# A change to a kernel

A Trainium2 kernel in Tile for eight cores. Each change is traced through the code before it is run; then its result is given, and at the end why.

## The inputs

From the reference program:

~~~python
kernel_name = 'mk_sandwich_d1_jaxref_r4_866f90'
~~~

The reference program's inputs, by name, type and shape, before any split over the cores:

~~~text
L0_attn_hidden_states: bfloat16 [8, 512, 512]
L0_attn_q_w: bfloat16 [512, 512]
L0_attn_q_b: bfloat16 [512]
L0_attn_k_w: bfloat16 [32, 512]
L0_attn_k_b: bfloat16 [32]
L0_attn_v_w: bfloat16 [32, 512]
L0_attn_v_b: bfloat16 [32]
L0_attn_o_w: bfloat16 [512, 512]
L0_attn_o_b: bfloat16 [512]
L0_ffn_router_weight: bfloat16 [8, 512]
L0_ffn_gate_up_proj: bfloat16 [8, 704, 512]
L0_ffn_down_proj: bfloat16 [8, 512, 352]
L0_ffn_sh_gate_w: bfloat16 [1408, 512]
L0_ffn_sh_up_w: bfloat16 [1408, 512]
L0_ffn_sh_down_w: bfloat16 [512, 1408]
L0_ffn_shared_gate_w: bfloat16 [1, 512]
~~~

## The kernel

This version passes the check below.

~~~python
import concourse.bass as bass
import concourse.tile as tile
from concourse import mybir
from concourse.libnrt import (
    PhysicalAddress,
    get_dma_mask_from_physical,
    logical_to_physical_core_id,
)
from concourse.masks import make_identity
FP = mybir.dt.float32
BF = mybir.dt.bfloat16
HF = mybir.dt.float16
I32 = mybir.dt.int32
U32 = mybir.dt.uint32
AF = mybir.ActivationFunctionType
OP = mybir.AluOpType
AX = mybir.AxisListType
ET = mybir.EngineType
GROUPS = [list(range(8))]
EPS = 1e-5
E_G1 = 256 + 704 + 704
E_G2 = 4 * 704
E_G3 = 3 * 512
E_G4 = 11 * 64
WARM = 12
FILL = 34
NT = 15
def input_shard_spec():
    cores = ("core_a", "core_b", "hbm")
    return {
        "L0_attn_hidden_states": (cores, None, None),
        "L0_attn_o_w": (cores, None),
        "L0_ffn_gate_up_proj": (cores, None, None),
        "L0_ffn_down_proj": (cores, None, None),
        "L0_ffn_sh_gate_w": (cores, None),
        "L0_ffn_sh_up_w": (cores, None),
        "L0_ffn_sh_down_w": (cores, None),
    }
SC = 64.0 / 9.0
def rstd_scaled(nc, pool, ve, n):
    y0 = pool.tile([128, n], I32, name="rs_y")
    nc.vector.tensor_scalar(y0[:], ve.bitcast(I32), -0.5, 1597463007.0, op0=OP.mult, op1=OP.add)
    y = y0[:].bitcast(FP)
    a = pool.tile([128, n], FP, name="rs_a")
    nc.vector.tensor_tensor(a[:], ve, y, op=OP.mult)
    t = pool.tile([128, n], FP, name="rs_t")
    nc.vector.tensor_tensor(t[:], a[:], y, op=OP.mult)
    w = pool.tile([128, n], FP, name="rs_w")
    nc.vector.scalar_tensor_tensor(w[:], t[:], -10.0 / 3.0, t[:], op0=OP.add, op1=OP.mult)
    r = pool.tile([128, n], FP, name="rs_r")
    nc.vector.scalar_tensor_tensor(r[:], w[:], 5.0, y, op0=OP.add, op1=OP.mult)
    return r[:]
def rstd(nc, pool, var, n):
    ve = pool.tile([128, n], FP, name="rs_v")
    nc.vector.tensor_scalar(ve[:], var, EPS, SC, op0=OP.add, op1=OP.mult)
    return rstd_scaled(nc, pool, ve[:], n)
def neg_mul(nc, pool, mean, rs, n):
    nb = pool.tile([128, n], FP, name="rs_b")
    nc.vector.scalar_tensor_tensor(nb[:], mean, -1.0, rs, op0=OP.mult, op1=OP.mult)
    return nb[:]
def sums_rstd(nc, pool, sm_, sq_, n):
    q = pool.tile([128, n], FP, name="mo_q")
    nc.vector.scalar_tensor_tensor(q[:], sm_, -SC / 512.0 / 512.0, sm_, op0=OP.mult, op1=OP.mult)
    mean = pool.tile([128, n], FP, name="mo_m")
    nc.vector.tensor_scalar(mean[:], sm_, 1.0 / 512.0, None, op0=OP.mult)
    v0 = pool.tile([128, n], FP, name="mo_v")
    nc.vector.scalar_tensor_tensor(v0[:], sq_, SC / 512.0, q[:], op0=OP.mult, op1=OP.add)
    ve = pool.tile([128, n], FP, name="mo_e")
    nc.vector.tensor_scalar(ve[:], v0[:], 0.0, EPS * SC, op0=OP.max, op1=OP.add)
    return mean[:], rstd_scaled(nc, pool, ve[:], n)
def kernel(tc: tile.TileContext, ins: dict, outs: list) -> None:
    nc = tc.nc
    out = outs[0]
    x_d = ins["L0_attn_hidden_states"]
    is0 = nc.sync.partition_id() == 0
    from contextlib import ExitStack
    with ExitStack() as es:
        P = lambda **k: es.enter_context(tc.tile_pool(**k))
        cst = P(name="cst", bufs=1)
        sm = P(name="sm", bufs=4)
        row0 = cst.tile([128, 128], BF, name="row0")
        nc.vector.memset(row0[:], 0.0)
        nc.vector.memset(row0[0:1, :], 1.0)
        ob = cst.tile([128, 512], BF, name="ob")
        nc.vector.memset(ob[:], 0.0)
        ident = cst.tile([128, 128], BF, name="ident")
        make_identity(nc, ident[:])
        x_sb = cst.tile([128, 4, 512], BF, name="x_sb")
        for t in range(2):
            nc.sync.dma_start(x_sb[:, 2 * t : 2 * t + 2, :], x_d[0, 256 * t : 256 * t + 256, :].rearrange("(t p) d -> p t d", p=128))
        rcv = P(name="rcv", bufs=1)
        g1 = rcv.tile([128, 8, E_G1], BF, name="g1")
        g2 = rcv.tile([128, 8, E_G2], BF, name="g2")
        g3 = rcv.tile([128, 8, E_G3], BF, name="g3")
        g4 = rcv.tile([128, 8, E_G4], BF, name="g4")
        act = P(name="act", bufs=1)
        as_ = ExitStack()
        A = lambda **k: as_.enter_context(tc.tile_pool(**k))
        raw = A(name="raw", bufs=1)
        qw = raw.tile([128, 4, 512], BF, name="qw")
        nc.sync.dma_start(qw[:], ins["L0_attn_q_w"].rearrange("(o p) d -> p o d", p=128))
        kvw = raw.tile([32, 2, 512], BF, name="kvw")
        nc.sync.dma_start(kvw[:, 0, :], ins["L0_attn_k_w"][:, :])
        nc.sync.dma_start(kvw[:, 1, :], ins["L0_attn_v_w"][:, :])
        kb4 = cst.tile([128, 1], BF, name="kb4")
        for j in range(4):
            nc.gpsimd.dma_start(kb4[32 * j : 32 * j + 32, :], ins["L0_attn_k_b"].rearrange("(p o) -> p o", o=1))
        qb = cst.tile([128, 4], BF, name="qb")
        with nc.allow_non_contiguous_dma(reason="bias"):
            nc.gpsimd.dma_start(qb[:], ins["L0_attn_q_b"].rearrange("(c p) -> p c", p=128))
        vb = cst.tile([128, 32], BF, name="vb")
        nc.gpsimd.dma_start(vb[:], ins["L0_attn_v_b"].rearrange("(o d) -> o d", o=1).broadcast_to([128, 32]))
        ow = raw.tile([64, 512], BF, name="ow")
        nc.sync.dma_start(ow[:], ins["L0_attn_o_w"][:, :])
        sg1 = raw.tile([128, 2, 512], BF, name="sg1")
        sg2 = raw.tile([48, 2, 512], BF, name="sg2")
        for i, n in enumerate(["L0_ffn_sh_gate_w", "L0_ffn_sh_up_w"]):
            nc.sync.dma_start(sg1[:, i, :], ins[n][0:128, :])
            nc.sync.dma_start(sg2[:, i, :], ins[n][128:176, :])
        ge1 = raw.tile([128, 5, 512], BF, name="ge1")
        ge2 = raw.tile([64, 512], BF, name="ge2")
        nc.sync.dma_start(ge1[:], ins["L0_ffn_gate_up_proj"][0, 0:640, :].rearrange("(b p) d -> p b d", p=128))
        nc.sync.dma_start(ge2[:], ins["L0_ffn_gate_up_proj"][0, 640:704, :])
        de = raw.tile([128, 4, 352], BF, name="de")
        nc.sync.dma_start(de[:], ins["L0_ffn_down_proj"][0].rearrange("(b p) i -> p b i", p=128))
        sd = raw.tile([64, 1408], BF, name="sd")
        nc.sync.dma_start(sd[:], ins["L0_ffn_sh_down_w"][:, :])
        nc.sync.dma_start(ob[0:1, :], ins["L0_attn_o_b"].rearrange("(o d) -> o d", o=1))
        rw = raw.tile([16, 512], BF, name="rw")
        nc.sync.dma_start(rw[0:8, :], ins["L0_ffn_router_weight"][:, :])
        nc.sync.dma_start(rw[8:9, :], ins["L0_ffn_shared_gate_w"][:, :])
        identh = cst.tile([128, 128], HF, name="identh")
        nc.vector.tensor_copy(identh[:], ident[:])
        tri = cst.tile([128, 128], BF, name="tri")
        nc.gpsimd.memset(tri[:], 1.0)
        nc.gpsimd.affine_select(out=tri[:], in_=tri[:], compare_op=OP.is_ge, fill=0.0, base=0,
                                pattern=[[1, 128]], channel_multiplier=-1)
        triS = cst.tile([128, 128], BF, name="triS")
        nc.gpsimd.memset(triS[:], 1.0)
        nc.gpsimd.affine_select(out=triS[:], in_=triS[:], compare_op=OP.is_ge, fill=0.0, base=-1,
                                pattern=[[1, 128]], channel_multiplier=-1)
        ones128 = cst.tile([128, 128], BF, name="ones128")
        nc.vector.memset(ones128[:], 1.0)
        mbase = cst.tile([8, 40], BF, name="mbase")
        nc.gpsimd.memset(mbase[:, 0:32], 128.0)
        nc.gpsimd.memset(mbase[:, 32:40], 1.0)
        nc.gpsimd.affine_select(out=mbase[:, 0:32], in_=mbase[:, 0:32], compare_op=OP.is_ge, fill=0.0, base=-1,
                                pattern=[[0, 4], [1, 8]], channel_multiplier=-1)
        nc.gpsimd.affine_select(out=mbase[:, 32:40], in_=mbase[:, 32:40], compare_op=OP.is_ge, fill=0.0, base=0,
                                pattern=[[1, 8]], channel_multiplier=-1)
        thr = cst.tile([8, 4], FP, name="thr")
        nc.gpsimd.iota(thr[:], pattern=[[128, 4]], base=0, channel_multiplier=0, allow_small_or_imprecise_dtypes=True)
        jio = cst.tile([1, 16], FP, name="jio")
        nc.gpsimd.iota(jio[:], pattern=[[1, 16]], base=0, channel_multiplier=0, allow_small_or_imprecise_dtypes=True)
        zero = cst.tile([128, 512], HF, name="zero")
        nc.gpsimd.memset(zero[:], 0.0)
        dr = P(name="dr", bufs=1, space=bass.MemoryType.DRAM)
        xs_d = dr.tile([NT * 128, 512], HF, name="xs_d")
        ys_d = dr.tile([NT * 128, 512], BF, name="ys_d")
        ohs = cst.tile([128, 40], BF, name="ohs")
        nc.vector.memset(ohs[:], 0.0)
        iota8 = cst.tile([128, 8], FP, name="iota8")
        nc.gpsimd.iota(iota8[:], pattern=[[1, 8]], base=0, channel_multiplier=0,
                       allow_small_or_imprecise_dtypes=True)
        snd = A(name="snd", bufs=1)
        s1 = snd.tile([128, E_G1], BF, name="s1")
        s2 = snd.tile([128, E_G2], BF, name="s2")
        s3 = snd.tile([128, E_G3], BF, name="s3")
        s4 = snd.tile([128, E_G4], BF, name="s4")
        x2 = act.tile([128, 4, 512], FP, name="x2")
        hT = act.tile([128, 4, 512], HF, name="hT")
        ev = [0]
        def evac(o, i):
            ev[0] += 1
            if ev[0] % 3 == 5:
                nc.scalar.copy(o, i)
            else:
                nc.vector.tensor_copy(o, i)
        with as_:
            pmm = A(name="pmm", bufs=3, space=bass.MemoryType.PSUM)
            wk = A(name="wk", bufs=1)
            pp = A(name="pp", bufs=2)
            p3 = A(name="p3", bufs=3)
            at_ps = ExitStack()
            pav = at_ps.enter_context(tc.tile_pool(name="pav", bufs=1, space=bass.MemoryType.PSUM))
            psc = at_ps.enter_context(tc.tile_pool(name="psc", bufs=2, space=bass.MemoryType.PSUM))
            def mmf():
                return pmm.tile([128, 512], FP, name="mm")
            def mmb(dt=BF):
                return pmm.tile([128, 1024], dt, name="mm")
            warm = mmf()
            for i in range(WARM):
                nc.tensor.matmul(warm[:], row0[:], row0[:].unsqueeze(1).broadcast_to([128, 4, 128]), start=(i == 0), stop=(i == WARM - 1))
            wkv = wk.tile([128, 4, 160], BF, name="wkv")
            ps = mmb()
            for k in range(4):
                for i in range(2):
                    nc.tensor.transpose(ps[:, k * 64 + i * 32 : k * 64 + i * 32 + 32], kvw[:, i, k * 128 : k * 128 + 128], ident[0:32, 0:32])
            psv = ps[:, 0:256].rearrange("p (k c) -> p k c", c=64)
            nc.scalar.copy(wkv[:, :, 0:128].rearrange("p k (j c) -> p k j c", c=32),
                           psv[:, :, 0:32].unsqueeze(2).broadcast_to([128, 4, 4, 32]))
            nc.scalar.copy(wkv[:, :, 128:160], psv[:, :, 32:64])
            wq = wk.tile([128, 4, 512], BF, name="wq")
            for kk in range(2):
                ps = mmb()
                for k2 in range(2):
                    k = 2 * kk + k2
                    for o in range(4):
                        nc.tensor.transpose(ps[:, k2 * 512 + o * 128 : k2 * 512 + o * 128 + 128],
                                            qw[:, o, k * 128 : k * 128 + 128], ident[:])
                nc.scalar.copy(wq[:, 2 * kk : 2 * kk + 2, :].rearrange("p a b -> p (a b)"), ps[:])
            xn = act.tile([128, 4, 512], HF, name="xn")
            xT = wk.tile([128, 4, 512], HF, name="xT")
            st = sm.tile([128, 4, 6], FP, name="st")
            mv = sm.tile([128, 4, 2], FP, name="mv")
            for t in range(4):
                nc.vector.bn_stats(out=st[:, t, :], in_=x_sb[:, t, :])
            for t in range(4):
                nc.vector.bn_aggr(out=mv[:, t, :], in_=st[:, t, :])
            rs = rstd(nc, sm, mv[:, :, 1], 4)
            for t in range(4):
                nc.vector.tensor_scalar(xn[:, t, :], x_sb[:, t, :], mv[:, t, 0:1], rs[:, t : t + 1], op0=OP.subtract, op1=OP.mult)
                ps = mmb(HF)
                for k in range(4):
                    nc.tensor.transpose(ps[:, k * 128 : k * 128 + 128], xn[:, t, k * 128 : k * 128 + 128], identh[:])
                nc.scalar.copy(xT[:, :, t * 128 : t * 128 + 128], ps[:, 0:512].rearrange("p (a b) -> p a b", b=128))
            def shard_a(k):
                ps = mmb()
                ks = slice(k * 128, k * 128 + 128)
                nc.tensor.transpose(ps[:, 0:64], ow[:, ks], ident[0:64, 0:64])
                for i in range(2):
                    b = 64 + i * 176
                    nc.tensor.transpose(ps[:, b : b + 128], sg1[:, i, ks], ident[:])
                    nc.tensor.transpose(ps[:, b + 128 : b + 176], sg2[:, i, ks], ident[0:48, 0:48])
                evac(s1[:, k * 64 : k * 64 + 64], ps[:, 0:64])
                evac(s1[:, 256:1664].rearrange("p (i k c) -> p i k c", i=2, k=4)[:, :, k, :],
                     ps[:, 64:416].rearrange("p (i c) -> p i c", i=2))
            def shard_b(k):
                ps = mmb()
                ks = slice(k * 128, k * 128 + 128)
                for b in range(5):
                    nc.tensor.transpose(ps[:, b * 128 : b * 128 + 128], ge1[:, b, ks], ident[:])
                nc.tensor.transpose(ps[:, 640:704], ge2[:, ks], ident[0:64, 0:64])
                evac(s2[:, k * 704 : k * 704 + 704], ps[:, 0:704])
            def shard_c(ci):
                c0 = (0, 128, 224)[ci]
                ps = mmb()
                for b in range(4):
                    nc.tensor.transpose(ps[:, b * 128 : b * 128 + 128], de[:, b, c0 : c0 + 128], ident[:])
                evac(s3[:, ci * 512 : ci * 512 + 512], ps[:, 0:512])
                if ci == 2:
                    nc.vector.memset(s3[0:32, 1024:1536], 0.0)
            def shard_d():
                ps = mmb()
                sdl = raw.tile([64, 3, 128], BF, name="sdl")
                for m in range(3):
                    nc.gpsimd.tensor_copy(sdl[:, m, :].rearrange("p (r c) -> p r c", c=16),
                                          sd[:].rearrange("p (r i) -> p r i", i=176)[:, :, 128 + 16 * m : 144 + 16 * m])
                for ck in range(11):
                    src = sd[:, 176 * ck : 176 * ck + 128] if ck < 8 else sdl[:, ck - 8, :]
                    nc.tensor.transpose(ps[:, ck * 64 : ck * 64 + 64], src, ident[0:64, 0:64])
                evac(s4[:], ps[:, 0:704])
            def router_w():
                ps = mmb()
                for k in range(4):
                    nc.tensor.transpose(ps[:, k * 16 : k * 16 + 9], rw[0:9, k * 128 : k * 128 + 128], ident[0:9, 0:9])
                evac(rT[:, :, 0:9], ps[:, 0:64].rearrange("p (a b) -> p a b", b=16)[:, :, 0:9])
            rT = act.tile([128, 4, 16], BF, name="rT")
            def evac_alt(o, i):
                ev[0] += 1
                if ev[0] % 2:
                    nc.scalar.copy(o, i)
                else:
                    nc.vector.tensor_copy(o, i)
            evac = evac_alt
            kT = wk.tile([128, 512], HF, name="kT")
            ps = mmf()
            for k in range(4):
                nc.tensor.matmul(ps[:], wkv[:, k, 0:128], xT[:, k, :], start=(k == 0), stop=(k == 3))
            nc.vector.tensor_scalar(kT[:], ps[:], kb4[:], None, op0=OP.add)
            qT = wk.tile([128, 4, 512], HF, name="qT")
            def qproj(hc):
                ps = mmf()
                for k in range(4):
                    nc.tensor.matmul(ps[:], wq[:, k, hc * 128 : hc * 128 + 128], xT[:, k, :], start=(k == 0), stop=(k == 3))
                nc.vector.tensor_scalar(qT[:, hc, :], ps[:], qb[:, hc : hc + 1], None, op0=OP.add)
            for k in range(2):
                shard_a(k)
            qproj(0)
            v1 = wk.tile([128, 4, 33], HF, name="v1")
            nc.gpsimd.memset(v1[:], 1.0)
            def vproj():
                ps = mmf()
                for t in range(4):
                    for k in range(4):
                        nc.tensor.matmul(ps[:, t * 32 : t * 32 + 32], xT[:, k, t * 128 : t * 128 + 128], wkv[:, k, 128:160],
                                         start=(k == 0), stop=(k == 3))
                nc.vector.tensor_tensor(v1[:, :, 0:32], ps[:, 0:128].rearrange("p (t c) -> p t c", c=32),
                                        vb[:].unsqueeze(1).broadcast_to([128, 4, 32]), op=OP.add)
            attnT = wk.tile([128, 4, 512], HF, name="attnT")
            sc = 32.0 ** -0.5
            coff = (0, 512, 1024, 896)
            def scores(hc, pr):
                pt = p3.tile([128, 2, 1280], BF, name="pt")
                for u, parts in enumerate((((0, 0),), ((1, 0), (3, 384)), ((2, 0),))):
                    ps = psc.tile([128, 2, 512], FP, name="ps_s")
                    w = 0
                    for c, o in parts:
                        n = 512 - 128 * c
                        for jj in range(2):
                            j = pr * 2 + jj
                            nc.tensor.matmul(ps[:, jj, o : o + n], kT[32 * j : 32 * j + 32, c * 128 : c * 128 + 128],
                                             qT[32 * j : 32 * j + 32, hc, c * 128 : 512], start=True, stop=True)
                        w = o + n
                    nc.scalar.activation(pt[:, :, u * 512 : u * 512 + w], ps[:, :, 0:w], AF.Exp, scale=sc)
                    for c, o in parts:
                        b = u * 512 + o
                        eng = nc.gpsimd if c < 2 else nc.vector
                        eng.tensor_tensor(pt[:, :, b : b + 128], pt[:, :, b : b + 128],
                                          tri[:].unsqueeze(1).broadcast_to([128, 2, 128]), op=OP.mult)
                return pt
            rcs = wk.tile([128, 4, 2, 4, 2], FP, name="rcs")
            pos = {}
            ats = {}
            def av(hc, pr, pt):
                po = pav.tile([128, 512], FP, name="po")
                for t in range(4):
                    for jj in range(2):
                        o = (t * 2 + jj) * 33
                        for c in range(t + 1):
                            b = coff[c] + (t - c) * 128
                            nc.tensor.matmul(po[:, o : o + 33], pt[:, jj, b : b + 128], v1[:, c, :],
                                             start=(c == 0), stop=(c == t))
                pv = po[:, 0:264].rearrange("p (t j c) -> p t j c", t=4, c=33)
                rc = rcs[:, hc, pr, :, :]
                nc.vector.reciprocal(rc, pv[:, :, :, 32])
                if pr == 0:
                    ats[hc] = pp.tile([128, 4, 128], HF, name="at")
                nc.vector.tensor_tensor(ats[hc][:, :, pr * 64 : pr * 64 + 64].rearrange("p t (j c) -> p t j c", c=32),
                                        pv[:, :, :, 0:32], rc.unsqueeze(3).broadcast_to([128, 4, 2, 32]), op=OP.mult)
            def av_out(hc):
                ps = mmb(HF)
                for t in range(4):
                    nc.tensor.transpose(ps[:, t * 128 : t * 128 + 128], ats[hc][:, t, :], identh[:])
                nc.vector.tensor_copy(attnT[:, hc, :], ps[:, 0:512])
            work = {0: [lambda: shard_a(2), lambda: shard_a(3), vproj, lambda: qproj(1)],
                    1: [lambda: shard_b(0), lambda: shard_b(1)], 2: [lambda: qproj(2), lambda: shard_b(2)],
                    3: [lambda: shard_b(3), lambda: shard_c(0)], 4: [lambda: qproj(3), lambda: shard_c(1)],
                    5: [lambda: shard_c(2)], 6: [shard_d], 7: [router_w]}
            prev = None
            for i in range(8):
                hc, pr = i // 2, i % 2
                pt = scores(hc, pr)
                evac = evac_alt if i == 0 else nc.vector.tensor_copy
                for f in work[i]:
                    f()
                if prev is not None:
                    av(*prev)
                if i in (3, 5, 7):
                    av_out(hc - 1)
                prev = (hc, pr, pt)
            av(*prev)
            av_out(3)
            with tc.collective(replica_groups=GROUPS, shared_outs=[g1[:], g2[:], g3[:], g4[:]], sems=4) as cc:
                for i, (g, s) in enumerate(((g1, s1), (g2, s2), (g3, s3), (g4, s4))):
                    inc = cc.remote_dma_broadcast_einops(g[:], s[:], remote_sem=cc.sems[i], repeat="R p f -> S p R f")
                    cc.wait_inc(cc.sems[i], inc, acquire=[g[:]])
            nc.sync.dma_start(xs_d[:, :].rearrange("(j p) d -> p j d", p=128), zero[:].unsqueeze(1).broadcast_to([128, NT, 512]))
            hn = xn
            lg = act.tile([128, 4, 16], FP, name="lg")
            sm2 = wk.tile([128, 4], FP, name="sm2")
            sq2 = wk.tile([128, 4], FP, name="sq2")
            junk = pp.tile([128, 512], BF, name="at")
            at_ps.close()
            pop = A(name="pop", bufs=1, space=bass.MemoryType.PSUM, reuse_waits="tile")
            pl_ = A(name="pl_", bufs=1, space=bass.MemoryType.PSUM, reuse_waits="tile")
            pos_ = [pop.tile([128, 512], FP, name="po%d" % t) for t in range(4)]
            for t in range(4):
                for k in range(3):
                    nc.tensor.matmul(pos_[t][:], attnT[:, k, t * 128 : t * 128 + 128], g1[:, :, k * 64 : k * 64 + 64],
                                     start=(k == 0), stop=False)
                nc.tensor.matmul(pos_[t][:], row0[:], ob[:], start=False, stop=False)
            for t in range(4):
                nc.tensor.matmul(pos_[t][:], attnT[:, 3, t * 128 : t * 128 + 128], g1[:, :, 192:256], start=False, stop=True)
            st = sm.tile([128, 2, 6], FP, name="st")
            mv = sm.tile([128, 2, 2], FP, name="mv")
            for u in range(2):
                nc.vector.bn_stats(out=st[:, u, :], in_=pos_[u][:])
            for u in range(2):
                nc.vector.bn_aggr(out=mv[:, u, :], in_=st[:, u, :])
            so = sm.tile([128, 2, 2], FP, name="so")
            for u in range(2):
                nc.scalar.activation(junk[:], pos_[2 + u][:], AF.Copy, accum_out=so[:, 0, u : u + 1])
                nc.scalar.activation(junk[:], pos_[2 + u][:], AF.Square, accum_out=so[:, 1, u : u + 1])
            for g in range(2):
                if g == 0:
                    mean, rs = mv[:, :, 0], rstd(nc, sm, mv[:, :, 1], 2)
                else:
                    mean, rs = sums_rstd(nc, sm, so[:, 0, :], so[:, 1, :], 2)
                nb = neg_mul(nc, sm, mean, rs, 2)
                for u in range(2):
                    t = 2 * g + u
                    nc.scalar.activation(x2[:, t, :], pos_[t][:], AF.Copy, scale=rs[:, u : u + 1])
                    nc.vector.scalar_tensor_tensor(x2[:, t, :], x2[:, t, :], nb[:, u : u + 1], x_sb[:, t, :], op0=OP.add, op1=OP.add,
                                                   accum_out=sm2[:, t : t + 1])
                    nc.scalar.activation(junk[:], x2[:, t, :], AF.Square, accum_out=sq2[:, t : t + 1])
            fill = pl_.tile([128, 512], FP, name="pl")
            for i in range(FILL):
                nc.tensor.matmul(fill[:], row0[:], row0[:].unsqueeze(1).broadcast_to([128, 4, 128]), start=(i == 0), stop=(i == FILL - 1))
            def logits(t):
                pl = pl_.tile([128, 512], FP, name="pl")
                for k in range(4):
                    nc.tensor.matmul(pl[:, 0:9], hT[:, k, t * 128 : t * 128 + 128], rT[:, k, 0:9], start=(k == 0), stop=(k == 3))
                nc.vector.tensor_copy(lg[:, t, 0:9], pl[:, 0:9])
            for g in range(2):
                gs = slice(2 * g, 2 * g + 2)
                mean, rs = sums_rstd(nc, sm, sm2[:, gs], sq2[:, gs], 2)
                if g == 1:
                    nb = neg_mul(nc, sm, mean, rs, 2)
                for u in range(2):
                    t = 2 * g + u
                    ts = slice(t * 128, t * 128 + 128)
                    if g == 0:
                        nc.vector.tensor_scalar(hn[:, t, :], x2[:, t, :], mean[:, u : u + 1], rs[:, u : u + 1], op0=OP.subtract, op1=OP.mult)
                    else:
                        nc.scalar.activation(hn[:, t, :], x2[:, t, :], AF.Identity, scale=rs[:, u : u + 1], bias=nb[:, u : u + 1])
                    pb = mmb(HF)
                    for k in range(4):
                        nc.tensor.transpose(pb[:, k * 128 : k * 128 + 128], hn[:, t, k * 128 : k * 128 + 128], identh[:])
                    nc.vector.tensor_copy(hT[:, :, ts], pb[:, 0:512].rearrange("p (a b) -> p a b", b=128))
                    if t > 0:
                        logits(t - 1)
            logits(3)
        pg = P(name="pg", bufs=2, space=bass.MemoryType.PSUM, reuse_waits="tile")
        py = P(name="py", bufs=2, space=bass.MemoryType.PSUM, reuse_waits="tile")
        pt_ = P(name="pt_", bufs=2, space=bass.MemoryType.PSUM, reuse_waits="tile")
        top = act.tile([128, 4, 8], FP, name="top")
        idx = act.tile([128, 4, 8], U32, name="idx")
        idf = act.tile([128, 4, 2], FP, name="idf")
        for t in range(4):
            nc.vector.max(out=top[:, t, :], in_=lg[:, t, 0:8])
        for t in range(4):
            nc.vector.max_index(out=idx[:, t, :], in_max=top[:, t, :], in_values=lg[:, t, 0:8])
        nc.vector.tensor_copy(idf[:], idx[:, :, 0:2])
        oh = act.tile([128, 2, 4, 8], FP, name="oh")
        for w in range(2):
            nc.vector.tensor_tensor(oh[:, w], iota8[:].unsqueeze(1).broadcast_to([128, 4, 8]),
                                    idf[:, :, w : w + 1].broadcast_to([128, 4, 8]), op=OP.is_equal)
        nc.vector.tensor_tensor(ohs[:, 0:32], oh[:, 0].rearrange("p a b -> p (a b)"), oh[:, 1].rearrange("p a b -> p (a b)"), op=OP.add)
        pr = py.tile([128, 512], FP, name="pyt")
        pcn = pt_.tile([128, 512], FP, name="pb")
        for t in range(4):
            nc.tensor.matmul(pcn[0:8, 0:128], ohs[:, t * 8 : t * 8 + 8], ones128[:], start=(t == 0), stop=(t == 3))
        nc.tensor.matmul(pr[:, 0:40], triS[:], ohs[:], start=True, stop=False, skip_group_check=True)
        for t in range(3):
            nc.tensor.matmul(pr[:, 8 * t + 8 : 32], ones128[:],
                             ohs[:, 8 * t : 8 * t + 8].unsqueeze(1).broadcast_to([128, 3 - t, 8]),
                             start=False, stop=False, skip_group_check=True)
        tl = act.tile([8, 4, 128], BF, name="tl")
        nc.vector.tensor_tensor(tl[:], pcn[0:8, 0:128].unsqueeze(1).broadcast_to([8, 4, 128]),
                                thr[:].unsqueeze(2).broadcast_to([8, 4, 128]), op=OP.is_gt)
        for t in range(4):
            nc.tensor.matmul(pr[:, 0:40], tl[:, t, :], mbase[:], start=False, stop=(t == 3), skip_group_check=True)
        ohp = act.tile([128, 2, 4, 8], FP, name="ohp")
        nc.vector.tensor_tensor(ohp[:].rearrange("p w t e -> p w (t e)"), oh[:].rearrange("p w t e -> p w (t e)"),
                                pr[:, 0:32].unsqueeze(1).broadcast_to([128, 2, 32]), op=OP.mult)
        slf = act.tile([128, 2, 4], FP, name="slf")
        nc.vector.tensor_reduce(slf[:], ohp[:], op=OP.add, axis=AX.X)
        slot = act.tile([128, 2, 4], U32, name="slot")
        nc.vector.tensor_copy(slot[:], slf[:])
        ej = act.tile([1, NT, 8], FP, name="ej")
        nc.vector.tensor_tensor(ej[:], jio[:, 0:NT].unsqueeze(2).broadcast_to([1, NT, 8]),
                                pr[0:1, 32:40].unsqueeze(1).broadcast_to([1, NT, 8]), op=OP.is_ge)
        ejf = act.tile([1, NT], FP, name="ejf")
        nc.vector.tensor_reduce(ejf[:], ej[:], op=OP.add, axis=AX.X)
        eji = act.tile([1, 16], I32, name="eji")
        nc.vector.tensor_scalar(eji[:, 0:NT], ejf[:], 7.0, None, op0=OP.min)
        th = act.tile([128, 2, 4], FP, name="th")
        nc.vector.tensor_tensor(th[:, 0, :], top[:, :, 0], top[:, :, 1], op=OP.subtract)
        nc.vector.tensor_copy(th[:, 1, :], lg[:, :, 8])
        nc.scalar.activation(th[:], th[:], AF.Tanh, scale=0.5)
        nc.vector.tensor_scalar(th[:], th[:], 0.5, 0.5, op0=OP.mult, op1=OP.add)
        w1 = th[:, 0, :]
        sgt = th[:, 1, :]
        w2 = act.tile([128, 4], FP, name="w2")
        nc.vector.tensor_scalar(w2[:], w1, -1.0, 1.0, op0=OP.mult, op1=OP.add)
        scat = []
        for w in range(2):
            for t in range(4):
                i = nc.gpsimd.indirect_dma_start(out=xs_d[:, :], out_offset=bass.IndirectOffsetOnAxis(ap=slot[:, w, t : t + 1], axis=0),
                                                 in_=hn[:, t, :], in_offset=None)
                for o in scat:
                    tc.declare_no_dep(i.ins, o.ins, reason="every slot index is used once")
                scat.append(i)
        ff = P(name="ff", bufs=3, reuse_waits="tile")
        fz = P(name="fz", bufs=2, reuse_waits="tile")
        fa = P(name="fa", bufs=1, reuse_waits="tile")
        dg = fa.tile([128, 2, 4, 128], HF, name="dg")
        x2h = fa.tile([128, 4, 512], HF, name="x2h")
        hs = fa.tile([128, 11, 512], BF, name="hs")
        gl = fa.tile([128, 8, 3, 128], BF, name="gl")
        for q in range(8):
            b = 256 + q * 176 + 128
            nc.gpsimd.tensor_copy(gl[:, q].rearrange("p m (r c) -> p m r c", c=16),
                                  g1[:, :, b : b + 48].rearrange("p r (m c) -> p m r c", c=16))
        for t in range(4):
            nc.gpsimd.tensor_scalar(dg[:, 0, t, :], ident[:], w1[:, t : t + 1], None, op0=OP.mult)
            nc.gpsimd.tensor_scalar(dg[:, 1, t, :], ident[:], w2[:, t : t + 1], None, op0=OP.mult)
            nc.gpsimd.tensor_copy(x2h[:, t, :], x2[:, t, :])
        xs = fa.tile([128, NT, 512], HF, name="xs")
        for j0, j1 in ((0, 2), (2, 6), (6, NT)):
            i = nc.sync.dma_start(xs[:, j0:j1, :], xs_d[j0 * 128 : j1 * 128, :].rearrange("(j p) d -> p j d", p=128))
            for o in scat:
                tc.add_manual_dep(i.ins, o.ins.name, mybir.DependencyInfo(mybir.DependencyClass.Sync, mybir.DependencyReason.DATA),
                                  reason="rows of every scatter")
        def gate_l(ck, k, up):
            b = 256 + up * 704 + k * 176
            if ck < 8:
                return g1[:, ck, b : b + 128]
            return gl[:, up * 4 + k, ck - 8, :]
        for ck in range(11):
            pgt = pg.tile([128, 512], FP, name="pgt")
            put = pg.tile([128, 512], FP, name="put")
            for k in range(4):
                nc.tensor.matmul(pgt[:], gate_l(ck, k, 0), hT[:, k, :], start=(k == 0), stop=(k == 3))
            for k in range(4):
                nc.tensor.matmul(put[:], gate_l(ck, k, 1), hT[:, k, :], start=(k == 0), stop=(k == 3))
            sl = ff.tile([128, 512], BF, name="sl")
            nc.scalar.activation(sl[:], pgt[:], AF.Silu)
            nc.vector.tensor_tensor(hs[:, ck, :], put[:], sl[:], op=OP.mult)
        eid = []
        for j in range(0, NT, 4):
            n = min(4, NT - j)
            _, v = nc.values_load_multi_w_load_instructions(eji[0:1, j : j + n], engines=[ET.PE], min_val=0, max_val=7,
                                                              skip_runtime_bounds_check_because="a count of at most 8 compares, clamped to 7")
            eid += list(v)
        def xpose(j):
            pb = pt_.tile([128, 1024], HF, name="pb")
            for k in range(4):
                nc.tensor.transpose(pb[:, k * 128 : k * 128 + 128], xs[:, j, k * 128 : k * 128 + 128], identh[:])
            xt = ff.tile([128, 4, 128], HF, name="xt")
            nc.scalar.copy(xt[:].rearrange("p a b -> p (a b)"), pb[:, 0:512])
            return xt
        def down(j, he):
            pb = pt_.tile([128, 1024], BF, name="pb")
            for ci, c0 in enumerate((0, 128, 224)):
                nc.tensor.transpose(pb[:, ci * 128 : ci * 128 + 128], he[:, c0 : c0 + 128], ident[:])
            heT = ff.tile([128, 384], BF, name="heT")
            nc.vector.tensor_copy(heT[:], pb[:, 0:384])
            pyt = py.tile([128, 512], FP, name="pyt")
            ge_ = g3[:, bass.ds(eid[j], 1), :].rearrange("p a b -> p (a b)")
            for ci in range(3):
                nc.tensor.matmul(pyt[:], heT[:, ci * 128 : ci * 128 + 128], ge_[:, ci * 512 : ci * 512 + 512],
                                 start=(ci == 0), stop=(ci == 2))
            yt = ff.tile([128, 512], BF, name="yt")
            nc.scalar.copy(yt[:], pyt[:])
            nc.sync.dma_start(ys_d[j * 128 : j * 128 + 128, :], yt[:])
        xts = {0: xpose(0), 1: xpose(1)}
        hes = {}
        for j in range(NT):
            pgt = pg.tile([128, 512], FP, name="pgt")
            put = pg.tile([128, 512], FP, name="put")
            xt = xts.pop(j)
            gu = g2[:, bass.ds(eid[j], 1), :].rearrange("p a b -> p (a b)")
            for k in range(4):
                nc.tensor.matmul(pgt[:, 0:352], xt[:, k, :], gu[:, k * 704 : k * 704 + 352], start=(k == 0), stop=(k == 3))
            for k in range(4):
                nc.tensor.matmul(put[:, 0:352], xt[:, k, :], gu[:, k * 704 + 352 : k * 704 + 704], start=(k == 0), stop=(k == 3))
            sl = ff.tile([128, 512], BF, name="sl")
            nc.scalar.activation(sl[:, 0:352], pgt[:, 0:352], AF.Silu)
            he = ff.tile([128, 352], BF, name="he")
            nc.vector.tensor_tensor(he[:], put[:, 0:352], sl[:, 0:352], op=OP.mult)
            hes[j] = he
            if j + 2 < NT:
                xts[j + 2] = xpose(j + 2)
            if j > 0:
                down(j - 1, hes.pop(j - 1))
        down(NT - 1, hes.pop(NT - 1))
        yg = fa.tile([128, 2, 4, 512], BF, name="yg")
        for t in range(4):
            for w in range(2):
                nc.gpsimd.indirect_dma_start(out=yg[:, w, t, :], out_offset=None, in_=ys_d[:, :],
                                             in_offset=bass.IndirectOffsetOnAxis(ap=slot[:, w, t : t + 1], axis=0))
        orc = g2[:].rearrange("p r f -> p (r f)")[:, 0 : 8 * 2048].rearrange("p (r t f) -> p r t f", r=8, t=4)
        osb = fa.tile([128, 4, 512], BF, name="osb")
        def final(t):
            ts = slice(t * 128, t * 128 + 128)
            pyt = pg.tile([128, 512], FP, name="pgt") if t % 2 == 0 else pg.tile([128, 512], FP, name="put")
            for ck in range(11):
                nc.tensor.matmul(pyt[:], hs[:, ck, ts], g4[:, :, ck * 64 : ck * 64 + 64], start=(ck == 0), stop=(ck == 10))
            pyr = py.tile([128, 512], FP, name="pyt")
            for w in range(2):
                nc.tensor.matmul(pyr[:], dg[:, w, t, :], yg[:, w, t, :], start=(w == 0), stop=(w == 1))
            sp = fz.tile([128, 512], FP, name="z")
            nc.scalar.activation(sp[:], pyt[:], AF.Copy, scale=sgt[:, t : t + 1])
            z = fz.tile([128, 512], FP, name="z2")
            zs = sm.tile([128, 2], FP, name="zs")
            nc.vector.scalar_tensor_tensor(z[:], pyr[:], 1.0, sp[:], op0=OP.mult, op1=OP.add, accum_out=zs[:, 0:1])
            jk = ff.tile([128, 512], BF, name="sl")
            nc.scalar.activation(jk[:], z[:], AF.Square, accum_out=zs[:, 1:2])
            mean, rs = sums_rstd(nc, sm, zs[:, 0:1], zs[:, 1:2], 1)
            nb = neg_mul(nc, sm, mean, rs, 1)
            zn = fz.tile([128, 512], HF, name="zn")
            nc.scalar.activation(zn[:], z[:], AF.Identity, scale=rs, bias=nb)
            nc.vector.tensor_tensor(osb[:, t, :], zn[:], x2h[:, t, :], op=OP.add)
        with tc.collective(replica_groups=GROUPS, shared_outs=[orc], sems=4) as cc:
            cc.wait_entry_barrier(synchronizes=[orc])
            for t in range(4):
                final(t)
                nc.sync.dma_start(out[0, t * 128 : t * 128 + 128, :], osb[:, t, :], cond=is0)
                for arm in tc.SwitchCoreId([ET.Pool]):
                    rank = arm.logical % 8
                    base = arm.logical - rank
                    dst = logical_to_physical_core_id(base, arm.node_id_4)
                    pa = PhysicalAddress.from_phys(dst, node_id=arm.node_id_4)
                    if rank == 0:
                        total = sum(bin(get_dma_mask_from_physical(logical_to_physical_core_id(base + r, arm.node_id_4), dst)).count("1")
                                    for r in range(1, 8))
                        cc.wait_inc(cc.sems[t], total, acquire=[orc[:, :, t, :]], block_collective=True)
                    else:
                        mask = get_dma_mask_from_physical(arm.pa.phys, dst)
                        cc.remote_dma(orc[:, rank, t, :], osb[:, t, :], remote_sem=cc.sems[t], pid=pa.pnc, routing_id=pa.rid,
                                      dma_engine_mask=mask)
                nc.sync.dma_start(out[1:8, t * 128 : t * 128 + 128, :].rearrange("r p d -> p r d"), orc[:, 1:8, t, :], cond=is0)
~~~

## The check

Each version is built for the chip and then run in the instruction-level simulator with its race detector on. The run must end, and the outputs must be finite and agree with the reference within bounds. A version can fail by a data race, a semaphore race, a deadlock, NaN or inf, wrong values, a read of memory that it has not written, or a refusal by the build. The simulator fills memory that was never written with NaN and refuses most reads of bytes that still belong to an earlier tile. Tile gives a tile its slot at its first write; tiles of one tag take their slots in the order in which the code first writes them, while other ready work may be reordered; a deadlock over slots is found when the kernel is built.

## Change 1, to the kernel above

~~~diff
--- before.py
+++ after.py
@@ -208,7 +208,10 @@
                     for o in range(4):
                         nc.tensor.transpose(ps[:, k2 * 512 + o * 128 : k2 * 512 + o * 128 + 128],
                                             qw[:, o, k * 128 : k * 128 + 128], ident[:])
-                nc.scalar.copy(wq[:, 2 * kk : 2 * kk + 2, :].rearrange("p a b -> p (a b)"), ps[:])
+                if kk == 0:
+                    nc.scalar.copy(wq[:, 0:2, :].rearrange("p a b -> p (a b)"), ps[:])
+                else:
+                    wq2 = ps
             xn = act.tile([128, 4, 512], HF, name="xn")
             xT = wk.tile([128, 4, 512], HF, name="xT")
             st = sm.tile([128, 4, 6], FP, name="st")
@@ -218,12 +221,22 @@
             for t in range(4):
                 nc.vector.bn_aggr(out=mv[:, t, :], in_=st[:, t, :])
             rs = rstd(nc, sm, mv[:, :, 1], 4)
+            mx = wk.tile([128, 4], FP, name="mx")
+            nc.gpsimd.tensor_copy(mx[:], mv[:, :, 0])
+            mx2 = wk.tile([128, 4], FP, name="mx2")
+            nc.gpsimd.tensor_tensor(mx2[:], mx[:], mx[:], op=OP.mult)
+            nc.gpsimd.tensor_scalar(mx2[:], mx2[:], SC, None, op0=OP.mult)
             for t in range(4):
                 nc.vector.tensor_scalar(xn[:, t, :], x_sb[:, t, :], mv[:, t, 0:1], rs[:, t : t + 1], op0=OP.subtract, op1=OP.mult)
                 ps = mmb(HF)
                 for k in range(4):
                     nc.tensor.transpose(ps[:, k * 128 : k * 128 + 128], xn[:, t, k * 128 : k * 128 + 128], identh[:])
-                nc.scalar.copy(xT[:, :, t * 128 : t * 128 + 128], ps[:, 0:512].rearrange("p (a b) -> p a b", b=128))
+                if t % 2 == 0:
+                    nc.scalar.copy(xT[:, :, t * 128 : t * 128 + 128], ps[:, 0:512].rearrange("p (a b) -> p a b", b=128))
+                else:
+                    nc.vector.tensor_copy(xT[:, :, t * 128 : t * 128 + 128], ps[:, 0:512].rearrange("p (a b) -> p a b", b=128))
+                if t == 2:
+                    nc.vector.tensor_copy(wq[:, 2:4, :].rearrange("p a b -> p (a b)"), wq2[:])
             def shard_a(k):
                 ps = mmb()
                 ks = slice(k * 128, k * 128 + 128)
@@ -283,9 +296,10 @@
                 ps = mmf()
                 for k in range(4):
                     nc.tensor.matmul(ps[:], wq[:, k, hc * 128 : hc * 128 + 128], xT[:, k, :], start=(k == 0), stop=(k == 3))
-                nc.vector.tensor_scalar(qT[:, hc, :], ps[:], qb[:, hc : hc + 1], None, op0=OP.add)
-            for k in range(2):
-                shard_a(k)
+                if hc == 0:
+                    nc.scalar.activation(qT[:, hc, :], ps[:], AF.Identity, bias=qb[:, hc : hc + 1])
+                else:
+                    nc.vector.tensor_scalar(qT[:, hc, :], ps[:], qb[:, hc : hc + 1], None, op0=OP.add)
             qproj(0)
             v1 = wk.tile([128, 4, 33], HF, name="v1")
             nc.gpsimd.memset(v1[:], 1.0)
@@ -343,7 +357,7 @@
                 for t in range(4):
                     nc.tensor.transpose(ps[:, t * 128 : t * 128 + 128], ats[hc][:, t, :], identh[:])
                 nc.vector.tensor_copy(attnT[:, hc, :], ps[:, 0:512])
-            work = {0: [lambda: shard_a(2), lambda: shard_a(3), vproj, lambda: qproj(1)],
+            work = {0: [lambda: shard_a(0), lambda: shard_a(1), lambda: shard_a(2), lambda: shard_a(3), vproj, lambda: qproj(1)],
                     1: [lambda: shard_b(0), lambda: shard_b(1)], 2: [lambda: qproj(2), lambda: shard_b(2)],
                     3: [lambda: shard_b(3), lambda: shard_c(0)], 4: [lambda: qproj(3), lambda: shard_c(1)],
                     5: [lambda: shard_c(2)], 6: [shard_d], 7: [router_w]}
@@ -360,50 +374,54 @@
                     av_out(hc - 1)
                 prev = (hc, pr, pt)
             av(*prev)
-            av_out(3)
             with tc.collective(replica_groups=GROUPS, shared_outs=[g1[:], g2[:], g3[:], g4[:]], sems=4) as cc:
                 for i, (g, s) in enumerate(((g1, s1), (g2, s2), (g3, s3), (g4, s4))):
                     inc = cc.remote_dma_broadcast_einops(g[:], s[:], remote_sem=cc.sems[i], repeat="R p f -> S p R f")
                     cc.wait_inc(cc.sems[i], inc, acquire=[g[:]])
             nc.sync.dma_start(xs_d[:, :].rearrange("(j p) d -> p j d", p=128), zero[:].unsqueeze(1).broadcast_to([128, NT, 512]))
-            hn = xn
-            lg = act.tile([128, 4, 16], FP, name="lg")
-            sm2 = wk.tile([128, 4], FP, name="sm2")
-            sq2 = wk.tile([128, 4], FP, name="sq2")
-            junk = pp.tile([128, 512], BF, name="at")
+            gow = wk.tile([128, 4, 512], HF, name="wq")
+            gv = g1[:, :, 0:256].rearrange("p r (k c) -> p k r c", k=4)
+            gs_ = wk.tile([128, 5], FP, name="gs_")
+            nc.vector.tensor_reduce(gs_[:, 0:4], gv, op=OP.add, axis=AX.XY)
+            nc.vector.tensor_reduce(gs_[:, 4:5], ob[:], op=OP.add, axis=AX.X)
+            nc.vector.tensor_scalar(gs_[:], gs_[:], 1.0 / 512.0, None, op0=OP.mult)
+            for k in range(4):
+                nc.vector.tensor_scalar(gow[:, k, :].rearrange("p (r c) -> p r c", c=64), gv[:, k], gs_[:, k : k + 1], None, op0=OP.subtract)
+            obh = pp.tile([128, 512], HF, name="at")
+            nc.vector.tensor_scalar(obh[:], ob[:], gs_[:, 4:5], None, op0=OP.subtract)
             at_ps.close()
             pop = A(name="pop", bufs=1, space=bass.MemoryType.PSUM, reuse_waits="tile")
             pl_ = A(name="pl_", bufs=1, space=bass.MemoryType.PSUM, reuse_waits="tile")
             pos_ = [pop.tile([128, 512], FP, name="po%d" % t) for t in range(4)]
-            for t in range(4):
-                for k in range(3):
-                    nc.tensor.matmul(pos_[t][:], attnT[:, k, t * 128 : t * 128 + 128], g1[:, :, k * 64 : k * 64 + 64],
-                                     start=(k == 0), stop=False)
-                nc.tensor.matmul(pos_[t][:], row0[:], ob[:], start=False, stop=False)
-            for t in range(4):
-                nc.tensor.matmul(pos_[t][:], attnT[:, 3, t * 128 : t * 128 + 128], g1[:, :, 192:256], start=False, stop=True)
-            st = sm.tile([128, 2, 6], FP, name="st")
-            mv = sm.tile([128, 2, 2], FP, name="mv")
-            for u in range(2):
-                nc.vector.bn_stats(out=st[:, u, :], in_=pos_[u][:])
-            for u in range(2):
-                nc.vector.bn_aggr(out=mv[:, u, :], in_=st[:, u, :])
-            so = sm.tile([128, 2, 2], FP, name="so")
-            for u in range(2):
-                nc.scalar.activation(junk[:], pos_[2 + u][:], AF.Copy, accum_out=so[:, 0, u : u + 1])
-                nc.scalar.activation(junk[:], pos_[2 + u][:], AF.Square, accum_out=so[:, 1, u : u + 1])
+            def opart(t, ks):
+                for k in ks:
+                    nc.tensor.matmul(pos_[t][:], attnT[:, k, t * 128 : t * 128 + 128], gow[:, k, :], start=(k == 0), stop=(k == 3))
+                if 0 in ks:
+                    nc.tensor.matmul(pos_[t][:], row0[:], obh[:], start=False, stop=False)
+            for t in range(4):
+                opart(t, (0, 1, 2))
+            av_out(3)
+            for t in range(4):
+                opart(t, (3,))
+            hn = xn
+            lg = act.tile([128, 4, 16], FP, name="lg")
+            sq = wk.tile([128, 2, 4], FP, name="sq")
+            junk = pp.tile([128, 512], BF, name="at")
+            junk2 = pp.tile([128, 512], BF, name="jk2")
+            for t in range(4):
+                if t % 2 == 0:
+                    nc.scalar.activation(junk[:], pos_[t][:], AF.Square, accum_out=sq[:, 0, t : t + 1])
+                else:
+                    nc.vector.scalar_tensor_tensor(junk2[:], pos_[t][:], 1.0, pos_[t][:], op0=OP.mult, op1=OP.mult, accum_out=sq[:, 0, t : t + 1])
             for g in range(2):
-                if g == 0:
-                    mean, rs = mv[:, :, 0], rstd(nc, sm, mv[:, :, 1], 2)
-                else:
-                    mean, rs = sums_rstd(nc, sm, so[:, 0, :], so[:, 1, :], 2)
-                nb = neg_mul(nc, sm, mean, rs, 2)
+                gs = slice(2 * g, 2 * g + 2)
+                ve = sm.tile([128, 2], FP, name="ve1")
+                nc.vector.tensor_scalar(ve[:], sq[:, 0, gs], SC / 512.0, EPS * SC, op0=OP.mult, op1=OP.add)
+                rs = rstd_scaled(nc, sm, ve[:], 2)
                 for u in range(2):
                     t = 2 * g + u
-                    nc.scalar.activation(x2[:, t, :], pos_[t][:], AF.Copy, scale=rs[:, u : u + 1])
-                    nc.vector.scalar_tensor_tensor(x2[:, t, :], x2[:, t, :], nb[:, u : u + 1], x_sb[:, t, :], op0=OP.add, op1=OP.add,
-                                                   accum_out=sm2[:, t : t + 1])
-                    nc.scalar.activation(junk[:], x2[:, t, :], AF.Square, accum_out=sq2[:, t : t + 1])
+                    nc.vector.scalar_tensor_tensor(x2[:, t, :], pos_[t][:], rs[:, u : u + 1], x_sb[:, t, :], op0=OP.mult, op1=OP.add)
+                    nc.scalar.activation(junk[:], x2[:, t, :], AF.Square, accum_out=sq[:, 1, t : t + 1])
             fill = pl_.tile([128, 512], FP, name="pl")
             for i in range(FILL):
                 nc.tensor.matmul(fill[:], row0[:], row0[:].unsqueeze(1).broadcast_to([128, 4, 128]), start=(i == 0), stop=(i == FILL - 1))
@@ -414,14 +432,16 @@
                 nc.vector.tensor_copy(lg[:, t, 0:9], pl[:, 0:9])
             for g in range(2):
                 gs = slice(2 * g, 2 * g + 2)
-                mean, rs = sums_rstd(nc, sm, sm2[:, gs], sq2[:, gs], 2)
-                if g == 1:
-                    nb = neg_mul(nc, sm, mean, rs, 2)
+                ve = sm.tile([128, 2], FP, name="ve2")
+                nc.vector.scalar_tensor_tensor(ve[:], sq[:, 1, gs], SC / 512.0, mx2[:, gs], op0=OP.mult, op1=OP.subtract)
+                nc.vector.tensor_scalar(ve[:], ve[:], 0.0, EPS * SC, op0=OP.max, op1=OP.add)
+                rs = rstd_scaled(nc, sm, ve[:], 2)
+                nb = neg_mul(nc, sm, mx[:, gs], rs, 2)
                 for u in range(2):
                     t = 2 * g + u
                     ts = slice(t * 128, t * 128 + 128)
-                    if g == 0:
-                        nc.vector.tensor_scalar(hn[:, t, :], x2[:, t, :], mean[:, u : u + 1], rs[:, u : u + 1], op0=OP.subtract, op1=OP.mult)
+                    if u == 0:
+                        nc.vector.tensor_scalar(hn[:, t, :], x2[:, t, :], mx[:, t : t + 1], rs[:, u : u + 1], op0=OP.subtract, op1=OP.mult)
                     else:
                         nc.scalar.activation(hn[:, t, :], x2[:, t, :], AF.Identity, scale=rs[:, u : u + 1], bias=nb[:, u : u + 1])
                     pb = mmb(HF)
~~~

### Trace

1. Diff, in order.
 - The second `wq` transpose bank is kept as `wq2` (tag `mm`, 3 slots). VectorE evacuates it at `t == 2`.
 - New `mx` and `mx2` (pool `wk`) are computed on GpSimd from `mv`.
 - `xT` evacuations alternate between ScalarE and VectorE.
 - `qproj(0)` evacuates by `activation` with `bias=qb[...]`.
 - `shard_a(0)` and `shard_a(1)` move into `work[0]`.
 - `av_out(3)` moves after the collective and `at_ps.close()`.
 - New `gow` (tag `wq`), `gs_`, and `obh` (tag `at`) appear. `opart` replaces the projection loops.
 - `so`, `sm2`, `sq2` and the second `st`/`mv` go. `sq`, `junk2` (pool `pp`, tag `jk2`), `ve1` and `ve2` come.
 - The second norm uses `mx` and `mx2`.

2. `wq2` and the `mm` slots. First writes run: warm, K/V, kk=0, kk=1, t=0, t=1, t=2. Does t=2 wait on a slot whose release waits on t=2? The release of `wq2` needs only `nc.vector.tensor_copy(wq[:, 2:4, :]..., wq2[:])`. That copy reads a bank filled by PE earlier and needs no t=2 transpose. On VectorE it follows the `xn` write for t=2, which is also free of PE's t=2 work. There is no cycle. `wq[:, 2:4]` is written before `qproj(0)` reads it.

3. `mx`: GpSimd reads `mv` in SBUF, which is legal. `mx2` becomes mean² · SC. The in-place multiply stays on its own partitions. Tile orders `mv` → `mx` → later VectorE reads.

4. `shard_a` move: all four calls still precede the collective, so `s1[:, k*64 ...]` is fully written before the broadcast of `s1`.

5. Tag `wq`: `gow` is 4·512·2 = 4096 bytes, equal to `wq`. Its first write waits for `qproj(3)` in trip 4, which does not depend on `gow`. Tag `at`: `ats[0..3]` take slots 0,1,0,1, `obh` takes 0 after `av_out(2)`, and `junk` takes the slot of `obh` or of `ats[3]`, whichever is free first. `av_out(3)` is written before the first `junk` write, so that wait is satisfiable.

6. PSUM after `at_ps.close()`: `pmm` 3 banks, `pop` 4, `pl_` 1, total 8. `av_out(3)` draws from `pmm`, still open. `opart(t,(0,1,2))` starts at k=0, adds row0·`obh` without start, and `(3,)` ends with stop. Each `pos_[t]` has its own bank, so no other start clears its bits.

7. Algebra: `gv` is p,k,r,c; the reduction over r,c divided by 512 is the row mean over 512 output columns. Subtracting it centres the projection, and `obh` centres the bias. So variance = sum of squares / 512, and the mean of `x2` equals `mx`. `ve2` = sq·SC/512 − mx²·SC, clamped, plus EPS·SC. The formulas agree with the old ones.

8. Operand legality of the odd-t squares: `nc.vector.scalar_tensor_tensor(junk2[:], pos_[t][:], 1.0, pos_[t][:], ...)`. Both tensor inputs are `pos_[t]`, a PSUM tile. The Trainium skill's PSUM page states that a VectorE instruction may take at most one tensor input from PSUM, and that the second one is read as zeros with no error. On the chip, `sq[:, 0, 1]` and `sq[:, 0, 3]` would then be 0 and `rs` about 1/sqrt(1e-5) ≈ 316. This breaks a hardware rule for t = 1 and 3 on every schedule.

9. `activation(..., bias=qb[:, hc:hc+1])`: `qb` is bf16 in SBUF. The Trainium skill allows pointer biases but does not say which dtype they need. It stays open and decides nothing.

10. SBUF space, per partition, small tiles padded to 32 bytes.
 - `rcv`: 26624+45056+24576+11264 = 107520.
 - `act`: 8192+4096+4096+128+256, plus 2560 for the later routing tiles, = 19328.
 - `cst`: about 8128.
 - `raw`: 4096+2048+1024+2048+2048+5120+1024+2816+2816+1024+768 = 24832.
 - `snd`: 3328+5632+3072+1408 = 13440.
 - `wk` before: 1280+4096+4096+1024+4096+288+4096+256+64 = 19296.
 - `pp` before: 2048. `p3`: 3·5120 = 15360. `sm` before: 4·544 = 2176.
 - Total before: 212128.

11. Limit: the SBUF page of the Trainium skill gives 224 − 16 ≈ 208 KiB. The old version fits, consistent with its passing. Growth: `wk` loses `sm2`, `sq2` (64) and gains `mx`, `mx2`, `gs_`, `sq` (128), +64. `pp` gains `jk2`, 2 slots of 512·2 = 1024 bytes, +2048. `sm` loses `so` and gains `ve1`, `ve2`, 4·32 = +128. The new total is 214368, which is 1376 over 208 KiB. Could the sum mislead? If the late 2560 bytes of `act` were not reserved while `wk`, `pp`, `raw` and `snd` live, 211808 would fit. `act` is one pool opened before them and outliving them, so its whole size sits beneath them.

12. Weighing: slot order, PSUM groups and algebra close. Two certain points remain: pools that exceed SBUF by 1376 bytes, met when the kernel is built, and a VectorE instruction with two PSUM inputs, which either a builder check or a wrong `rs` would expose. The first met is at the build, so refusal is forecast; wrong values from the zeroed second input is the next likeliest.

Verdict before the run: the build refuses it (chance of passing: 14 in 100).

### Result

The version was refused by the build.

~~~text
AssertionError: scalar_tensor_tensor: in0 and in1 cannot both be in PSUM; an instruction reads at most one non-scalar input from PSUM (copy one to SBUF first)
~~~

## Trying a fix

Step 8 found this: `in0` and `in1` of the odd-`t` squares are both `pos_[t][:]`. A repair must take the sum of squares from one PSUM input on VectorE. `bn_stats` does, and dropping `junk2` also removes the 2048 bytes of step 11.

~~~diff
--- before.py
+++ after.py
@@ -408,10 +408,13 @@
             sq = wk.tile([128, 2, 4], FP, name="sq")
             junk = pp.tile([128, 512], BF, name="at")
-            junk2 = pp.tile([128, 512], BF, name="jk2")
             for t in range(4):
                 if t % 2 == 0:
                     nc.scalar.activation(junk[:], pos_[t][:], AF.Square, accum_out=sq[:, 0, t : t + 1])
                 else:
-                    nc.vector.scalar_tensor_tensor(junk2[:], pos_[t][:], 1.0, pos_[t][:], op0=OP.mult, op1=OP.mult, accum_out=sq[:, 0, t : t + 1])
+                    st = sm.tile([128, 6], FP, name="st")
+                    mv = sm.tile([128, 2], FP, name="mv")
+                    nc.vector.bn_stats(out=st[:], in_=pos_[t][:])
+                    nc.vector.bn_aggr(out=mv[:], in_=st[:])
+                    nc.vector.tensor_scalar(sq[:, 0, t : t + 1], mv[:, 1:2], 512.0, None, op0=OP.mult)
             for g in range(2):
                 gs = slice(2 * g, 2 * g + 2)
~~~

`bn_stats` reads PSUM once, and 512 times the variance equals the sum of squares because `gow` and `obh` centre each row. Tags `st` and `mv` exist already, so by step 10's count the total falls from 214368 to 212320 bytes, about 500 under about 212,800. The margin is thin, and the bf16 `bias=qb[...]` of step 9 or a later fault may still surface, though construction went past that line. Passing is likelier than not. Chance of passing: 77 in 100.

The patched version passed the check.

The run confirms that the build accepts the patched version and that its outputs agree with the reference; it was not run on a chip. The patch cures the fault: for the sum of squares VectorE now reads each odd bank once, through `bn_stats`. It gives up the one-instruction square with its accumulator and keeps odd `t` on VectorE. No run tested the removal of `junk2` alone, so its need is not proven. The "must" in the reasoning before the patch was too strict: a copy of one operand to SBUF, as the message proposes, or a ScalarE square for odd `t` would also keep to the rule.

## Why change 1 failed

The rule that decides the case is the Trainium skill's PSUM page: a VectorE instruction takes at most one tensor input from PSUM, and one tile given twice counts as two. The immediate 1.0 is no tensor. Before the change these lines kept to it: `bn_stats` and the ScalarE activations each had one tensor input, and the later `scalar_tensor_tensor` worked on `x2` and `x_sb`, both in SBUF.

On a chip. The build refuses this version, so no program exists and nothing reaches a chip.

The trace in hindsight. The forecast of a refusal was right. Step 8 named the fault, quoting the line and the one-PSUM-input rule. Step 12 did not rest the refusal on it alone: it counted the SBUF total as a second certain ground met at the build, and left open whether the two PSUM inputs would show as a builder check or as a wrong `rs`. The message settles that it is a builder check.

Steps 10 to 12 add a second cause, "pools that exceed SBUF by 1376 bytes", called certain; the message reports no lack of space. The patched version drops `jk2` and adds no pool bytes by the trace's own sums, since its `st` and `mv` share the `sm` tags of the first norm's larger tiles. Its pass at 212320 bytes therefore does not test the failing version's total. The sum sets pool bytes added by hand against a page's rounded "≈208 KiB", so the overflow remains unproved and should not have been called certain.

Step 9's bf16 bias is settled for the check: the patched version keeps it.

To carry over. When a change gives a VectorE instruction a tensor input from PSUM, check that it is the only tensor input that lies in PSUM. The same tile given twice counts as two; immediates and pointer scalars do not count.
